# A change to a kernel

A Trainium2 kernel in Tile for eight cores. Each change is traced through the code before it is run; then its result is given, and at the end why.

## The inputs

From the reference program:

~~~python
kernel_name = 'mk_conv_preact_d2_conv_nchw192_d9bba0'
_drawn_inputs = setup_float32
def setup_float32(seed: int = 0):
    np.random.seed(seed)
    _w = jnp.asarray
    def _rec_inputs():
        import jax
        import jax.numpy as jnp
        _gk = jax.random.key(0)
        x = -0.0002221 + 1 * jax.random.normal(jax.random.fold_in(_gk, 1), (8, 192, 128, 128), jnp.float32)
        return x
    x = _rec_inputs()
    def _L0_conv_setup():
        import jax, jax.numpy as jnp
        import numpy as np
        from jax import lax
        DIM = 192
        HEADS = 4
        EPS = 1e-12
        def _l2norm(t):
            n = jnp.sqrt(jnp.sum(t * t, axis=-1, keepdims=True))
            return t / jnp.maximum(n, EPS)
        key = jax.random.key(0)
        k1, k2, k3, k4 = jax.random.split(key, 4)
        b, c, h, w = (8, DIM, 128, 128)
        x = jax.random.normal(k1, (b, c, h, w), dtype=jnp.float32)
        w_qkv = jax.random.normal(k2, (3 * c, c), dtype=jnp.float32) * (1.0 / np.sqrt(c))
        w_dw = jax.random.normal(k3, (3 * c, 1, 3, 3), dtype=jnp.float32) * (1.0 / 3.0)
        temperature = jnp.ones((HEADS, 1, 1), dtype=jnp.float32)
        w_proj = jax.random.normal(k4, (c, c), dtype=jnp.float32) * (1.0 / np.sqrt(c))
        return {'x': x, 'w_qkv': w_qkv, 'w_dw': w_dw, 'temperature': temperature, 'w_proj': w_proj}
    _L0_conv_all = _L0_conv_setup()
    _L0_conv_in = {k: v for k, v in _L0_conv_all.items() if k in ('w_qkv', 'w_dw', 'temperature', 'w_proj', )}
    del _L0_conv_all
    def _L1_conv_setup():
        import jax, jax.numpy as jnp
        import numpy as np
        from jax import lax
        B, C, H, W = (8, 192, 224, 224)
        P = 16
        key = jax.random.key(0)
        k1, k2, k3 = jax.random.split(key, 3)
        X = jax.random.normal(k1, (B, C, H, W), dtype=jnp.float32)
        weights = jax.random.uniform(k2, (C, 1, 1, P), dtype=jnp.float32)
        bias = jax.random.uniform(k3, (C,), dtype=jnp.float32)
        return {'X': X, 'weights': weights, 'bias': bias}
    _L1_conv_all = _L1_conv_setup()
    _L1_conv_in = {k: v for k, v in _L1_conv_all.items() if k in ('weights', 'bias', )}
    del _L1_conv_all
    return {
        "x": x,
        "L0_conv_w_qkv": _L0_conv_in["w_qkv"],
        "L0_conv_w_dw": _L0_conv_in["w_dw"],
        "L0_conv_temperature": _L0_conv_in["temperature"],
        "L0_conv_w_proj": _L0_conv_in["w_proj"],
        "L1_conv_weights": _L1_conv_in["weights"],
        "L1_conv_bias": _L1_conv_in["bias"],
    }
def setup_float32(seed=0):
    import zlib
    import numpy as np
    out = dict(_drawn_inputs(seed))
    spreads = {'L0_conv_temperature': (1.0, 0.2)}
    factors = {}
    for name, (base, spread) in spreads.items():
        noise = np.random.default_rng([zlib.crc32(name.encode()), seed]).standard_normal(out[name].shape)
        drawn = base * np.exp(spread * noise) if base else spread * noise
        out[name] = jnp.asarray(drawn.astype(out[name].dtype))
    for name, factor in factors.items():
        out[name] = (out[name] * factor).astype(out[name].dtype)
    return out
def setup_inputs():
    return {k: jnp.asarray(v).astype(jnp.bfloat16) for k, v in setup_float32(0).items()}
~~~

## The kernel

This version passes the check below.

~~~python
import ml_dtypes
import numpy as np
import concourse.bass as bass
from concourse import mybir
from concourse.libnrt import PhysicalAddress, get_dma_mask_from_physical, logical_to_physical_core_id
BF = mybir.dt.bfloat16
F32 = mybir.dt.float32
ALU = mybir.AluOpType
ACTF = mybir.ActivationFunctionType
AX = mybir.AxisListType
ENG = mybir.EngineType
GROUPS = [list(range(8))]
NB = 8
NR = 16
W = 128
C = 192
XW = 130
def input_shard_spec():
    return {}
class K:
    def __init__(self, tc, ins, outs):
        self.tc, self.nc, self.ins, self.out = tc, tc.nc, ins, outs[0]
        self.load = {"a": 0.0, "d": 0.0}
    def evac(self, out, in_, n):
        a, d = 0.06 + 0.83 * n / 1000, 0.06 + 1.1 * n / 1000
        if self.load["a"] + a <= self.load["d"] + d:
            self.load["a"] += a
            self.nc.scalar.copy(out, in_)
        else:
            self.load["d"] += d
            self.nc.vector.tensor_copy(out=out, in_=in_)
    def rsqrt(self, out, in_):
        self.nc.scalar.activation(out=out, in_=in_, func=ACTF.Ln)
        self.nc.scalar.activation(out=out, in_=out, func=ACTF.Exp, scale=-0.5)
    def const(self, eng, name, arr, dtype=F32):
        nc = self.nc
        arr = np.asarray(arr, dtype=np.float32 if dtype == F32 else ml_dtypes.bfloat16)
        flat = np.ascontiguousarray(arr.reshape(arr.shape[0], -1))
        t = nc.inline_tensor(flat)
        s = self.cp.tile(list(flat.shape), dtype, name=name)
        eng.dma_start(out=s[:], in_=t[:, :])
        return s
    def bank(self):
        return self.pt.tile([128, 512], F32, name="pt")
    def split3(self, name, src, shape):
        nc = self.nc
        o = self.sm.tile(list(shape) + [3], BF, name=name)
        d = self.sm.tile(list(shape), F32, name=name + "d")
        ax = (slice(None),) * len(shape)
        nc.vector.tensor_copy(out=o[ax + (0,)], in_=src)
        nc.vector.tensor_tensor(out=d[:], in0=src, in1=o[ax + (0,)], op=ALU.subtract)
        nc.vector.tensor_copy(out=o[ax + (1,)], in_=d[:])
        nc.vector.tensor_tensor(out=d[:], in0=d[:], in1=o[ax + (1,)], op=ALU.subtract)
        nc.vector.tensor_copy(out=o[ax + (2,)], in_=d[:])
        return o
    def setup_consts(self):
        nc = self.nc
        ch = np.arange(C) // 6
        cA, cB = np.arange(128), 128 + np.arange(128) % 64
        g2 = np.zeros((96, 2, 2, 128))
        for hf in range(2):
            for t, cc in enumerate((cA, cB)):
                g2[:, hf, t, :] = ch[hf * 96:hf * 96 + 96][:, None] == ch[cc][None, :]
        q2 = np.zeros((128, 2, 2, 128))
        for t, ci in enumerate((cA, cB)):
            for u, co in enumerate((cA, cB)):
                q2[:, t, u, :] = ch[ci][:, None] == ch[co][None, :]
        gi = np.arange(96) // 6
        self.Ib = self.const(nc.scalar, "Ib", np.eye(128), BF)
        self.D32 = self.const(nc.sync, "D32", np.tile(np.eye(32), (4, 1)), BF)
        msk = np.ones((8, 96, 2))
        msk[0, :, 0] = 0
        msk[7, :, 1] = 0
        mt = nc.inline_tensor(msk.astype(np.float32))
        self.mask = self.cp.tile([96, 2], F32, name="mask")
        nc.sync.dma_start(out=self.mask[:], in_=mt[bass.ds(self.pid, 1), :, :])
        self.G1 = self.const(nc.sync, "G1", (gi[:, None] == gi[None, :]) / 48.0)
        self.late_consts = lambda: (
            self.const(nc.sync, "If", np.eye(128)),
            self.const(nc.sync, "G2", g2, BF),
            self.const(nc.sync, "Q2", q2, BF),
            self.const(nc.sync, "J", np.eye(128)[::-1], BF))
    def load_weights(self, tmp):
        nc, ins = self.nc, self.ins
        wq, dw = ins["L0_conv_w_qkv"], ins["L0_conv_w_dw"]
        self.wrow = wrow = tmp.tile([96, 6, C], BF, name="wrow")
        self.dwp = dwp = tmp.tile([96, 6, 9], BF, name="dwp")
        for s in range(2):
            nc.scalar.dma_start(out=wrow[48 * s:48 * s + 48, 0:4, :], in_=wq[192 * s:192 * s + 192, :].rearrange("(h i) c -> i h c", h=4))
            nc.scalar.dma_start(out=dwp[48 * s:48 * s + 48, 0:4, :], in_=dw[192 * s:192 * s + 192, :, :, :].rearrange("(h i) o a b -> i h (o a b)", h=4))
        nc.scalar.dma_start(out=wrow[:, 4:6, :], in_=wq[384:576, :].rearrange("(h i) c -> i h c", h=2))
        nc.scalar.dma_start(out=dwp[:, 4:6, :], in_=dw[384:576, :, :, :].rearrange("(h i) o a b -> i h (o a b)", h=2))
    def load_late(self, tmp):
        nc, ins = self.nc, self.ins
        self.wl = tmp.tile([96, 2, 16], BF, name="wl")
        nc.sync.dma_start(out=self.wl[:], in_=ins["L1_conv_weights"][:, :, :, :].rearrange("(t c) a b m -> c t (a b m)", t=2))
        self.wpr = tmp.tile([96, 2, C], BF, name="wpr")
        nc.sync.dma_start(out=self.wpr[:], in_=ins["L0_conv_w_proj"][:, :].rearrange("(t o) c -> o t c", t=2))
        self.tb = tmp.tile([48, 4], BF, name="tb")
        nc.sync.dma_start(out=self.tb[:], in_=ins["L0_conv_temperature"][:, :, :].rearrange("h a b -> (a b h)").partition_broadcast(48))
        self.bb = bb = tmp.tile([128, 2], BF, name="bb")
        self.wt1 = wt = tmp.tile([128, 2, 16], BF, name="wt")
        bi, lw = ins["L1_conv_bias"], ins["L1_conv_weights"]
        for lo, hi, c0, t in ((0, 128, 0, 0), (0, 64, 128, 1), (64, 128, 128, 1)):
            n = hi - lo
            nc.sync.dma_start(out=bb[lo:hi, t:t + 1], in_=bi[c0:c0 + n].rearrange("(p o) -> p o", o=1))
            nc.sync.dma_start(out=wt[lo:hi, t, :], in_=lw[c0:c0 + n, :, :, :].rearrange("c a b m -> c (a b m)"))
        self.If, self.G2, self.Q2, self.J = self.late_consts()
    def setup_fills(self):
        nc = self.nc
        self.S = self.tmp.tile([128, 6, 3, 3, 7], BF, name="S")
        nc.gpsimd.memset(self.S[:], 0.0)
        self.U = []
        for n in range(3):
            u = self.cp.tile([128, 3, 5, 130], BF, name=f"U{n}")
            nc.gpsimd.memset(u[:].rearrange("p i k w -> p (i k) w")[:, :, 0:130:129], 0.0)
            self.U.append(u)
        self.XA, self.XB = [], []
        for n in range(2):
            for lst, rows, nm in ((self.XA, NR, "XA"), (self.XB, NR // 2, "XB")):
                u = self.cp.tile([128, rows, XW], BF, name=f"{nm}{n}")
                nc.gpsimd.memset(u[:, :, 128:130], 1.0)
                lst.append(u)
        self.onesf = self.cp.tile([128, 128], F32, name="onesf")
        nc.gpsimd.memset(self.onesf[:], 1.0)
        self.WpT = self.cp.tile([96, 4, C], BF, name="WpT")
        nc.gpsimd.memset(self.WpT[:], 0.0)
        self.Apad = []
        for n in range(2):
            a = self.cp.tile([96, 4, 96], BF, name=f"Apad{n}")
            nc.gpsimd.memset(a[:], 0.0)
            self.Apad.append(a)
    def setup_wt(self):
        nc = self.nc
        self.WT = []
        for hf in range(2):
            t = self.cp.tile([96, 576], BF, name=f"WT{hf}")
            for lo, hi in ((0, 4), (4, 6)):
                ps = self.bank()
                for hh in range(lo, hi):
                    nc.tensor.matmul(ps[0:96, (hh - lo) * 96:(hh - lo) * 96 + 96], lhsT=self.wrow[:, hh, hf * 96:hf * 96 + 96], rhs=self.Ib[0:96, 0:96], start=(hh == lo), stop=True, skip_group_check=True)
                nc.vector.tensor_copy(out=t[:, lo * 96:hi * 96], in_=ps[0:96, 0:(hi - lo) * 96])
            self.WT.append(t)
    def setup_band(self):
        nc, tmp, S = self.nc, self.tmp, self.S
        rp = self.bank()
        sel = tmp.tile([96, 3, 4, 32], BF, name="sel")
        nc.gpsimd.tensor_copy(out=sel[:], in_=self.Ib[0:96, 0:96].rearrange("p (i c) -> p i c", i=3).unsqueeze(2).broadcast_to([96, 3, 4, 32]))
        for i in range(3):
            nc.tensor.matmul(rp[:, i * 54:(i + 1) * 54], lhsT=sel[:, i].rearrange("p j c -> p (j c)"), rhs=self.dwp[:].rearrange("p h t -> p (h t)"), start=(i == 0), stop=True, skip_group_check=True)
        rps = tmp.tile([128, 162], BF, name="rps")
        nc.vector.tensor_copy(out=rps[:], in_=rp[:, 0:162])
        rv = rps[:].rearrange("p (i h a k) -> p h i a k", i=3, h=6, a=3)
        for j in range(4):
            for ky in range(3):
                nc.gpsimd.tensor_copy(out=S[32 * j:32 * j + 32, :, :, :, j + 2 - ky], in_=rv[32 * j:32 * j + 32, :, :, ky, :])
        nc.gpsimd.tensor_copy(out=S[0:32, :, :, :, 6], in_=rv[0:32, :, :, 2, :])
        self.band = self.cp.tile([128, 18, 3, 7, 32], BF, name="band")
        self.bv = self.band[:].rearrange("p g k j c -> p (g k j) c")
        self.sv = S[:].rearrange("p h i k j -> p (h i k j)")
    def setup_late(self):
        nc = self.nc
        for h2 in range(2):
            ps = self.bank()
            for hl in range(2):
                h = 2 * h2 + hl
                for t in range(2):
                    o = hl * C + t * 96
                    nc.tensor.matmul(ps[0:48, o:o + 96], lhsT=self.wpr[:, t, 48 * h:48 * h + 48], rhs=self.Ib[0:96, 0:96], start=(hl == 0 and t == 0), stop=True, skip_group_check=True)
            nc.vector.tensor_copy(out=self.WpT[0:48, 2 * h2:2 * h2 + 2, :].rearrange("p h o -> p (h o)"), in_=ps[0:48, 0:2 * C])
        self.temp = self.cp.tile([48, 4], F32, name="temp")
        nc.gpsimd.tensor_copy(out=self.temp[:], in_=self.tb[:])
        self.bias = self.cp.tile([128, 2], F32, name="bias")
        nc.gpsimd.tensor_copy(out=self.bias[:], in_=self.bb[:])
        self.tsum = self.cp.tile([128, 2], F32, name="tsum")
        nc.vector.tensor_reduce(out=self.tsum[:], in_=self.wt1[:], axis=AX.X, op=ALU.add)
        nc.vector.tensor_scalar(out=self.tsum[:], in0=self.tsum[:], scalar1=-8.0, scalar2=None, op0=ALU.mult)
    def band_chunk(self, n, eng):
        sl = slice(63 * n, 63 * n + 63)
        eng.tensor_tensor(out=self.bv[:, sl, :], in0=self.D32[:].unsqueeze(1).broadcast_to([128, 63, 32]), in1=self.sv[:, sl].unsqueeze(2).broadcast_to([128, 63, 32]), op=ALU.mult)
    def setup_circ_seq(self, tmp):
        nc, wl = self.nc, self.wl
        d = tmp.tile([96, 2, 256], BF, name="dseq")
        for t in range(2):
            nc.gpsimd.tensor_copy(out=d[:, t, 7:127].rearrange("p (m k) -> p m k", k=8), in_=wl[:, t, 1:16].unsqueeze(2).broadcast_to([96, 15, 8]))
        nc.gpsimd.tensor_copy(out=d[:, :, 0:7], in_=wl[:, :, 0:1].broadcast_to([96, 2, 7]))
        nc.gpsimd.tensor_copy(out=d[:, :, 127:128], in_=wl[:, :, 0:1])
        nc.gpsimd.tensor_copy(out=d[:, :, 128:256], in_=d[:, :, 0:128])
        self.dD = nc.dram_tensor("circ_seq", [C, 256], BF)
        nc.sync.dma_start(out=self.dD[:, :].rearrange("(t c) i -> c t i", t=2), in_=d[:])
    def setup_circ(self, k):
        nc = self.nc
        t = self.late.tile([128, 32, 128], BF, name=f"circ{k}")
        for a in range(2):
            nc.sync.dma_start(out=t[:, 16 * a:16 * a + 16, :], in_=bass.AP(self.dD[:, :].tensor, (32 * k + 16 * a) * 256, [[1, 128], [256, 16], [1, 128]]))
        self.circ.append(t)
    def gn1_stats(self, s, mid=None, n=4):
        nc, xr = self.nc, s["xr"]
        pl = self.sm.tile([96, 2, 2], F32, name="pl", bufs=2)
        bs = self.sm.tile([96, 4, 6], F32, name="bs")
        mv = self.sm.tile([96, 2], F32, name="mv")
        ac = self.sm.tile([96, 2, 4], F32, name="ac")
        for c in range(4):
            nc.vector.bn_stats(out=bs[:, c, :], in_=xr[:, 0, 1 + 4 * c:5 + 4 * c, :].rearrange("p r w -> p (r w)"))
        nc.vector.bn_aggr(out=mv[:], in_=bs[:])
        for c in range(n):
            for k, f in ((0, ACTF.Identity), (1, ACTF.Square)):
                m = NR // n
                jk = self.jp.tile([96, m * W], BF, name="jk")
                nc.scalar.activation(out=jk[:], in_=xr[:, 1, 1 + m * c:1 + m * c + m, :].rearrange("p r w -> p (r w)"), func=f, scale=1.0 if k == 0 else (NR * W) ** -0.5, accum_out=ac[:, k, c:c + 1])
        nc.vector.tensor_copy(out=pl[:, 0, 0:1], in_=mv[:, 0:1])
        nc.vector.tensor_tensor(out=pl[:, 0, 1:2], in0=mv[:, 0:1], in1=mv[:, 0:1], op=ALU.mult)
        nc.vector.tensor_tensor(out=pl[:, 0, 1:2], in0=pl[:, 0, 1:2], in1=mv[:, 1:2], op=ALU.add)
        if mid is not None:
            mid()
        nc.vector.tensor_reduce(out=pl[:, 1, :], in_=ac[:, :, 0:n], axis=AX.X, op=ALU.add)
        nc.vector.tensor_scalar(out=pl[:, 1, 0:1], in0=pl[:, 1, 0:1], scalar1=1.0 / (NR * W), scalar2=None, op0=ALU.mult)
        self.load["d"] += 3.0
        self.load["a"] += 4.0
        s["pl"] = pl[:].rearrange("p t s -> p (t s)")
    def item_e(self, s):
        s["EA"] = self.sm.tile([96, 8, 4], F32, name="EA")
        return s["EA"][:], s["pl"], "R p f -> S p R f"
    def gn1_coef(self, s):
        nc, sm, b = self.nc, self.sm, s["b"]
        e4 = sm.tile([96, 2, 2], F32, name="e4")
        nc.vector.tensor_reduce(out=e4[:].rearrange("p t s -> p (t s)"), in_=s["EA"][:].rearrange("p r f -> p f r"), axis=AX.X, op=ALU.add)
        ps = self.bank()
        nc.tensor.matmul(ps[0:96, 0:4], lhsT=self.G1[:], rhs=e4[:].rearrange("p t s -> p (t s)"), start=True, stop=True)
        MR = sm.tile([96, 2, 2], F32, name="MR", bufs=3)
        nc.vector.tensor_copy(out=MR[:].rearrange("p t s -> p (t s)"), in_=ps[0:96, 0:4])
        var = sm.tile([96, 2], F32, name="var")
        nc.vector.tensor_tensor(out=var[:], in0=MR[:, :, 0], in1=MR[:, :, 0], op=ALU.mult)
        nc.vector.tensor_tensor(out=var[:], in0=MR[:, :, 1], in1=var[:], op=ALU.subtract)
        nc.vector.tensor_scalar(out=var[:], in0=var[:], scalar1=1e-5, scalar2=None, op0=ALU.add)
        self.rsqrt(MR[:, :, 1], var[:])
        s["MR"] = MR
    def gn1_const(self, s):
        nc, MR = self.nc, s["MR"]
        m3 = self.split3("m3", MR[:, :, 0], [96, 2])
        ps = self.bank()
        for t in range(2):
            for hf in range(2):
                o = (hf * 2 + t) * 128
                nc.tensor.matmul(ps[:, 3 * t:3 * t + 3], lhsT=self.G2[:, o:o + 128], rhs=m3[:, hf, :], start=(hf == 0 and t == 0), stop=(hf == 1), skip_group_check=True)
        MB = self.sm.tile([128, 2], F32, name="MB", bufs=4)
        nc.vector.tensor_reduce(out=MB[:], in_=ps[:, 0:6].rearrange("p (t n) -> p t n", t=2), axis=AX.X, op=ALU.add)
        nc.vector.tensor_scalar(out=MB[:], in0=MB[:], scalar1=1.0 / 6.0, scalar2=None, op0=ALU.mult)
        nc.vector.tensor_tensor(out=MB[:], in0=MB[:], in1=self.bias[:], op=ALU.add)
        s["MB"] = MB
    def load_x(self, b):
        nc, x = self.nc, self.ins["x"]
        xr = self.xp.tile([96, 2, 18, W], BF, name="xr")
        src = x[b, :, :, :].rearrange("(t c) h w -> c t h w", t=2)
        nc.sync.dma_start(out=xr[:, :, 1:17, :], in_=src[:, :, bass.ds(self.y0, NR), :])
        nc.sync.dma_start(out=xr[:, :, 0, :], in_=src[:, :, bass.ds(self.ytop, 1), :].rearrange("c t h w -> c t (h w)"))
        nc.sync.dma_start(out=xr[:, :, 17, :], in_=src[:, :, bass.ds(self.ybot, 1), :].rearrange("c t h w -> c t (h w)"))
        return xr
    def center(self, s):
        nc, b, xr = self.nc, s["b"], s["xr"]
        wt = []
        for hf in range(2):
            t = self.wp.tile([96, 576], BF, name=f"wt{hf}")
            nc.vector.tensor_scalar(out=t[:], in0=self.WT[hf][:], scalar1=s["MR"][:, hf, 1:2], scalar2=None, op0=ALU.mult)
            wt.append(t)
        xc = self.xcp.tile([96, 2, 18, W], BF, name="xc")
        for hf in range(2):
            m = s["MR"][:, hf, 0:1]
            nc.vector.tensor_scalar(out=xc[:, hf, 1:17, :], in0=xr[:, hf, 1:17, :], scalar1=m, scalar2=None, op0=ALU.subtract)
            for y, t in ((0, 0), (17, 1)):
                nc.vector.tensor_scalar(out=xc[:, hf, y, :], in0=xr[:, hf, y, :], scalar1=m, scalar2=self.mask[:, t:t + 1], op0=ALU.subtract, op1=ALU.mult)
        self.load["d"] += 4
        s["xc"], s["wt"] = xc, wt
    def one(self, s, hh):
        nc, xc, wt = self.nc, s["xc"], s["wt"]
        U = self.U[hh % 3]
        xm = [xc[:, hf, 1:17, :].rearrange("c (k j) w -> c j k w", j=4) for hf in range(2)]
        for i in range(3):
            P = self.pu.tile([128, 512], F32, name="pu")
            col = slice(hh * 96 + 32 * i, hh * 96 + 32 * i + 32)
            for hf in range(2):
                for j in range(4):
                    nc.tensor.matmul(P[32 * j:32 * j + 32, :], lhsT=wt[hf][:, col], rhs=xm[hf][:, j], start=(hf == 0), stop=(hf == 1), tile_position=(0, 32 * j))
            self.evac(U[:, i, 0:4, 1:129], P[:].rearrange("p (k w) -> p k w", k=4), 512)
        PH = self.pu.tile([128, 512], F32, name="pu")
        for i in range(3):
            col = slice(hh * 96 + 32 * i, hh * 96 + 32 * i + 32)
            for hf in range(2):
                for j in range(4):
                    nc.tensor.matmul(PH[32 * j:32 * j + 32, i * W:(i + 1) * W], lhsT=wt[hf][:, col], rhs=xc[:, hf, 0 if j == 3 else 17, :], start=(hf == 0 and i == 0), stop=(hf == 1), tile_position=(0, 32 * j), skip_group_check=True)
        self.evac(U[:, :, 4, 1:129], PH[:, 0:384].rearrange("p (i w) -> p i w", i=3), 384)
    def dw(self, s, hh, fill):
        nc = self.nc
        U = self.U[hh % 3]
        sT = self.sp.tile([128, NR, 96], BF, name="sT")
        s["sT", hh] = sT
        for i in range(3):
            g = 3 * hh + i
            T = self.bank()
            Tr = T[:].rearrange("p (r c) -> p r c", r=NR)
            first = True
            for kx in range(3):
                for blk in range(4):
                    r0 = 4 * blk - 1
                    lo, hi = max(r0, 0), min(r0 + 6, NR)
                    nc.tensor.matmul(T[:, lo * 32:hi * 32], lhsT=U[:, i, blk, kx:kx + W], rhs=self.band[:, g, kx, lo - r0:hi - r0, :], start=first, stop=False, skip_group_check=True)
                    first = False
                nc.tensor.matmul(Tr[:, 0:NR:NR - 1, :], lhsT=U[:, i, 4, kx:kx + W], rhs=self.band[:, g, kx, 5:7, :], start=False, stop=(kx == 2), skip_group_check=True)
            self.evac(sT[:, :, 32 * i:32 * i + 32], Tr, 512)
            fill(4 * hh + i)
    def gram(self, s, hh):
        nc, sT = self.nc, s.pop(("sT", hh))
        if hh < 4:
            if hh == 0:
                s["Gs"] = self.sm.tile([96, 196], F32, name="Gs")
            G = self.bank()
            for r in range(NR):
                nc.tensor.matmul(G[0:96, 0:96], lhsT=sT[:, r, :], rhs=sT[:, r, :], start=(r == 0), stop=(r == NR - 1))
            Gs = s["Gs"]
            nc.vector.tensor_copy(out=Gs[:, hh * 48:hh * 48 + 48], in_=G[0:96, 48:96])
            Gd = self.sm.tile([96, 96], F32, name="Gd0")
            nc.vector.tensor_tensor(out=Gd[:], in0=G[0:96, 0:96], in1=self.If[0:96, 0:96], op=ALU.mult)
            nc.vector.tensor_reduce(out=Gs[:, 192 + hh:193 + hh], in_=Gd[:], axis=AX.X, op=ALU.add)
            self.load["d"] += 0.5
        else:
            if hh == 4:
                s["vc"] = self.vp.tile([96, 2, NR, W], BF, name="vc")
            for q in range(4):
                V = self.bank()
                for r in range(4):
                    nc.tensor.matmul(V[0:96, r * W:(r + 1) * W], lhsT=sT[:, 4 * q + r, :], rhs=self.Ib[:], start=(r == 0), stop=True, skip_group_check=True)
                self.evac(s["vc"][:, hh - 4, 4 * q:4 * q + 4, :].rearrange("p r w -> p (r w)"), V[0:96, :], 512)
    def dummy(self):
        d = self.sm.tile([8, 16], F32, name="EAd")
        return d[:], self.onesf[0:1, 0:16], "R p f -> S (R p) f"
    def item_g(self, s):
        s["GA"] = self.gp.tile([96, 8, 196], F32, name="GA")
        return s["GA"][:], s["Gs"][:], "R p f -> S p R f"
    def item_s(self, s):
        s["SA"] = self.sm.tile([128, 8, 4], F32, name="SA")
        return s["SA"][:], s["s4"], "R p f -> S p R f"
    def exchange(self, items, send=None):
        shared = [d for d, _, _ in items]
        if send is not None:
            shared += [g[:, :, :] for g in self.gat[send["b"]]]
        with self.tc.collective(replica_groups=GROUPS, shared_outs=shared, sems=len(items) + (3 if send is not None else 0)) as cc:
            inc = [cc.remote_dma_broadcast_einops(dst, src, remote_sem=sem, repeat=pattern) for sem, (dst, src, pattern) in zip(cc.sems, items)]
            for sem, n, (dst, _, _) in zip(cc.sems, inc, items):
                cc.wait_inc(sem, n, acquire=[dst])
            if send is not None:
                self.send_out(cc, cc.sems[-3:], send, not items)
    def send_out(self, cc, sems, s, own_barrier):
        nc, b = self.nc, s["b"]
        gat, FT = self.gat[b], s["FT"]
        for arm in self.tc.SwitchCoreId([ENG.Pool, ENG.SP], n=256):
            r = arm.logical % 8
            base = arm.logical - r
            def phys(q):
                return PhysicalAddress.from_phys(logical_to_physical_core_id(base + q, arm.node_id_4), node_id=arm.node_id_4)
            if r != 0:
                t = phys(0)
                for g, F, sem in zip(gat, FT, sems):
                    cc.remote_dma(g[r, :, :], F[:], remote_sem=sem, pid=t.pnc, routing_id=t.rid, dma_engine_mask=get_dma_mask_from_physical(arm.pa.phys, t.phys))
            else:
                if own_barrier:
                    cc.wait_entry_barrier(synchronizes=[g[:, :, :] for g in gat])
                n = sum(get_dma_mask_from_physical(phys(q).phys, arm.pa.phys).bit_count() for q in range(1, 8))
                o = self.out[b, :, :, :].rearrange("c (r h) w -> c r (h w)", r=8)
                for k, (g, F, sem) in enumerate(zip(gat, FT, sems)):
                    if k < 2:
                        parts = [(slice(0, 128), slice(0, 128), slice(1024 * k, 1024 * k + 1024))]
                    else:
                        parts = [(slice(64 * a, 64 * a + 64), slice(128, 192), slice(1024 * a, 1024 * a + 1024)) for a in range(2)]
                    for ps, cs, fs in parts:
                        nc.sync.dma_start(out=o[cs, 0, fs], in_=F[ps, :])
                    cc.wait_inc(sem, n, acquire=[g[:, :, :]])
                    for ps, cs, fs in parts:
                        nc.sync.dma_start(out=o[cs, 1:8, fs], in_=g[1:8, ps, :].rearrange("r p f -> p r f"))
    def attn_a(self, s):
        nc, b, sm = self.nc, s["b"], self.sm
        Gt = sm.tile([96, 196], F32, name="Gt")
        nc.vector.tensor_reduce(out=Gt[:], in_=s["GA"][:].rearrange("p r f -> p f r"), axis=AX.X, op=ALU.add)
        rn = sm.tile([96, 4], F32, name="rn")
        nc.vector.tensor_scalar(out=rn[:], in0=Gt[:, 192:196], scalar1=1e-24, scalar2=None, op0=ALU.max)
        self.rsqrt(rn[:], rn[:])
        Gd = sm.tile([96, 4, 48], F32, name="Gd")
        nc.vector.tensor_tensor(out=Gd[:], in0=rn[:].unsqueeze(2).broadcast_to([96, 4, 48]), in1=self.If[0:96, 48:96].unsqueeze(1).broadcast_to([96, 4, 48]), op=ALU.mult)
        ps = self.bank()
        nc.tensor.matmul(ps[0:48, 0:192], lhsT=self.onesf[0:96, 0:48], rhs=Gd[:].rearrange("p h n -> p (h n)"), start=True, stop=True)
        nc.vector.tensor_tensor(out=rn[0:48, :], in0=rn[0:48, :], in1=self.temp[:], op=ALU.mult)
        lg = sm.tile([48, 4, 48], F32, name="lg")
        nc.vector.tensor_tensor(out=lg[:], in0=Gt[0:48, 0:192].rearrange("p (h n) -> p h n", h=4), in1=rn[0:48, :].unsqueeze(2).broadcast_to([48, 4, 48]), op=ALU.mult)
        nc.vector.tensor_tensor(out=lg[:], in0=lg[:], in1=ps[0:48, 0:192].rearrange("p (h n) -> p h n", h=4), op=ALU.mult)
        mx = sm.tile([48, 4], F32, name="mx")
        nc.vector.tensor_reduce(out=mx[:], in_=lg[:], axis=AX.X, op=ALU.max)
        nc.vector.tensor_tensor(out=lg[:], in0=lg[:], in1=mx[:].unsqueeze(2).broadcast_to([48, 4, 48]), op=ALU.subtract)
        nc.scalar.activation(out=lg[:], in_=lg[:], func=ACTF.Exp)
        nc.vector.tensor_reduce(out=mx[:], in_=lg[:], axis=AX.X, op=ALU.add)
        nc.vector.reciprocal(out=mx[:], in_=mx[:])
        A = self.Apad[b % 2]
        for p in range(2):
            nc.vector.tensor_tensor(out=A[0:48, p::2, 48 * p:48 * p + 48], in0=lg[:, p::2, :], in1=mx[:, p::2].unsqueeze(2).broadcast_to([48, 2, 48]), op=ALU.mult)
        s["A"] = A
        self.load["d"] += 5
    def attn_b(self, s):
        nc, A, b = self.nc, s["A"], s["b"]
        MT = self.sm.tile([96, 2, C], BF, name="MT")
        pm = self.bank()
        for h in range(4):
            nc.tensor.matmul(pm[0:96, (h // 2) * C:(h // 2) * C + C], lhsT=A[:, h, :], rhs=self.WpT[:, h, :], start=(h == 0), stop=(h % 2 == 1), skip_group_check=True)
        nc.vector.tensor_copy(out=MT[:].rearrange("p t o -> p (t o)"), in_=pm[0:96, 0:2 * C])
        s["MT"] = MT
        s["XA"], s["XB"] = self.XA[b % 2], self.XB[b % 2]
        self.load["d"] += 0.5
    def x1t(self, s, r2):
        nc, xc, vc, MT = self.nc, s["xc"], s["vc"], s["MT"]
        ps = self.bank()
        for rr in range(2):
            r = 2 * r2 + rr
            for hf in range(2):
                o = rr * C + hf * 96
                nc.tensor.matmul(ps[:, o:o + 96], lhsT=xc[:, hf, 1 + r, :], rhs=self.Ib[0:96, 0:96], start=(rr == 0 and hf == 0), stop=False, skip_group_check=True)
            for hf in range(2):
                nc.tensor.matmul(ps[:, rr * C:rr * C + C], lhsT=vc[:, hf, r, :], rhs=MT[:, hf, :], start=False, stop=(hf == 1), skip_group_check=True)
        pv = ps[:, 0:2 * C].rearrange("p (r c) -> p r c", r=2)
        a, h = divmod(2 * r2, 8)
        self.evac(s["XA"][:, 2 * r2:2 * r2 + 2, 0:128], pv[:, :, 0:128], 256)
        self.evac(s["XB"][:, h:h + 2, 64 * a:64 * a + 64], pv[:, :, 128:192], 128)
    def stats(self, s, t):
        nc, sm = self.nc, self.sm
        X, rows = (s["XA"], NR) if t == 0 else (s["XB"], NR // 2)
        ps = self.bank()
        for r in range(rows):
            nc.tensor.matmul(ps[:, 0:129], lhsT=X[:, r, 0:128], rhs=X[:, r, 0:129], start=(r == 0), stop=(r == rows - 1))
        if t == 0:
            s["s4t"] = sm.tile([128, 2, 2], F32, name="s4")
            s["s4"] = s["s4t"][:].rearrange("p t s -> p (t s)")
        s4 = s["s4t"]
        dg = sm.tile([128, 128], F32, name="dg")
        nc.vector.tensor_tensor(out=dg[:], in0=ps[:, 0:128], in1=self.If[:], op=ALU.mult)
        nc.vector.tensor_copy(out=s4[:, t, 0:1], in_=ps[:, 128:129])
        nc.vector.tensor_reduce(out=s4[:, t, 1:2], in_=dg[:], axis=AX.X, op=ALU.add)
        self.load["d"] += 0.45
    def coef(self, s):
        nc, sm, b = self.nc, self.sm, s["b"]
        st = sm.tile([128, 4], F32, name="st")
        nc.vector.tensor_reduce(out=st[:], in_=s["SA"][:].rearrange("p r f -> p f r"), axis=AX.X, op=ALU.add)
        s3 = self.split3("s3", st[:], [128, 4])
        ps = self.bank()
        for u in range(2):
            for t in range(2):
                o = (t * 2 + u) * 128
                nc.tensor.matmul(ps[:, u * 6:u * 6 + 6], lhsT=self.Q2[:, o:o + 128], rhs=s3[:, 2 * t:2 * t + 2, :].rearrange("p s n -> p (s n)"), start=(t == 0 and u == 0), stop=(t == 1), skip_group_check=True)
        mm = sm.tile([128, 2, 2], F32, name="mm")
        nc.vector.tensor_reduce(out=mm[:].rearrange("p t s -> p (t s)"), in_=ps[:, 0:12].rearrange("p (t n) -> p t n", n=3), axis=AX.X, op=ALU.add)
        nc.vector.tensor_scalar(out=mm[:], in0=mm[:], scalar1=1.0 / (6 * W * W), scalar2=None, op0=ALU.mult)
        sr = sm.tile([128, 2], F32, name="sr")
        so = sm.tile([128, 2], F32, name="so")
        nc.vector.tensor_tensor(out=sr[:], in0=mm[:, :, 0], in1=mm[:, :, 0], op=ALU.mult)
        nc.vector.tensor_tensor(out=sr[:], in0=mm[:, :, 1], in1=sr[:], op=ALU.subtract)
        nc.vector.tensor_scalar(out=sr[:], in0=sr[:], scalar1=1e-5, scalar2=None, op0=ALU.add)
        self.rsqrt(sr[:], sr[:])
        nc.vector.tensor_tensor(out=so[:], in0=mm[:, :, 0], in1=self.tsum[:], op=ALU.mult)
        nc.vector.tensor_tensor(out=so[:], in0=so[:], in1=sr[:], op=ALU.mult)
        nc.vector.tensor_tensor(out=so[:], in0=so[:], in1=s["MB"][:], op=ALU.add)
        s["sr"], s["so"] = sr, so
        self.load["d"] += 1.5
    def l1(self, s, k):
        nc, XA, XB = self.nc, s["XA"], s["XB"]
        if k == 0:
            s["OT"] = self.big.tile([128, NR, 128], BF, name="OT")
            s["OB"] = self.big.tile([128, 8, 2, 64], BF, name="OB")
        OT, OB = s["OT"], s["OB"]
        L = self.bank()
        xb = XB[:, :, 0:128].rearrange("p h (a c) -> p a h c", a=2)
        for c in range(32):
            x = XA[:, :, 32 * k + c] if k < 4 else xb[:, :, :, 32 * (k - 4) + c]
            nc.tensor.matmul(L[:, c * NR:c * NR + NR], lhsT=self.circ[k][:, c, :], rhs=x, start=(c == 0), stop=True, skip_group_check=True)
        Lv = L[:].rearrange("p (c h) -> p h c", h=NR)
        if k < 4:
            self.evac(OT[:, :, 32 * k:32 * k + 32], Lv, 512)
        else:
            self.evac(OB[:, :, :, 32 * (k - 4):32 * (k - 4) + 32].rearrange("p h a c -> p a h c"), Lv.rearrange("p (a h) c -> p a h c", a=2), 512)
    def final(self, s, q):
        nc = self.nc
        if q == 0:
            s["FT"] = [self.fp.tile([128, 1024], BF, name=f"FT{n}") for n in range(3)]
        t = 0 if q < 4 else 1
        Fp, Xp = self.bank(), self.bank()
        O, X, h0 = (s["OT"][:], s["XA"], 4 * q) if q < 4 else (s["OB"][:].rearrange("p h a c -> p h (a c)"), s["XB"], 4 * (q - 4))
        for r in range(4):
            nc.tensor.matmul(Fp[:, r * W:(r + 1) * W], lhsT=O[:, h0 + r, :], rhs=self.J[:], start=(r == 0), stop=True, skip_group_check=True)
        for r in range(4):
            nc.tensor.matmul(Xp[:, r * W:(r + 1) * W], lhsT=X[:, h0 + r, 0:128], rhs=self.Ib[:], start=(r == 0), stop=True, skip_group_check=True)
        Fa = self.fap.tile([128, 512], F32, name="Fa")
        nc.scalar.activation(out=Fa[:], in_=Fp[:], func=ACTF.Identity, scale=s["sr"][:, t:t + 1], bias=s["so"][:, t:t + 1])
        nc.vector.tensor_tensor(out=s["FT"][q // 2][:, (q % 2) * 512:(q % 2) * 512 + 512], in0=Xp[:], in1=Fa[:], op=ALU.add)
        self.load["a"] += 0.48
        self.load["d"] += 0.62
    def run(self):
        from contextlib import ExitStack
        tc, nc = self.tc, self.nc
        nc.scalar.preload_act_table_set("natural_log_exp_and_others")
        pid = nc.sync.partition_id()
        self.pid = pid
        self.y0 = pid * NR
        self.ytop = ((pid + 7) % 8) * NR + (NR - 1)
        self.ybot = ((pid + 1) % 8) * NR
        self.gat = [[nc.dram_tensor(f"gat{b}_{n}", [8, 128, 1024], BF) for n in range(3)] for b in range(NB)]
        with ExitStack() as es:
            def pool(name, bufs, **kw):
                return es.enter_context(tc.tile_pool(name=name, bufs=bufs, **kw))
            PS = bass.MemoryType.PSUM
            self.cp = pool("cp", 1)
            self.pu = pool("pu", 4, space=PS)
            self.pt = pool("pt", 4, space=PS)
            self.xp = pool("xp", 2)
            self.xcp = pool("xcp", 2)
            self.wp = pool("wp", 2)
            self.vp = pool("vp", 1)
            self.sp = pool("sp", 3)
            self.sm = pool("sm", 1)
            st = {b: dict(b=b) for b in range(NB)}
            self.late = pool("late", 1)
            self.circ = []
            with tc.tile_pool(name="tmp", bufs=1) as tmp, tc.manual_schedule(engines={ENG.PE, ENG.DVE, ENG.Activation, ENG.Pool}):
                self.tmp = self.jp = tmp
                st[0]["xr"] = self.load_x(0)
                self.setup_consts()
                self.load_weights(tmp)
                self.setup_fills()
                st[1]["xr"] = self.load_x(1)
                self.load_late(tmp)
                self.gn1_stats(st[0], self.setup_wt, 1)
                self.setup_band()
                self.exchange([self.item_e(st[0])])
                self.gn1_coef(st[0])
                self.center(st[0])
                self.band_chunk(0, nc.vector)
                self.setup_circ_seq(tmp)
                self.band_chunk(1, nc.gpsimd)
                self.band_chunk(2, nc.gpsimd)
                self.one(st[0], 0)
                self.setup_late()
                self.gn1_const(st[0])
                self.one(st[0], 1)
                self.gn1_stats(st[1])
                self.exchange([self.item_e(st[1])])
                self.band_chunk(3, nc.gpsimd)
                self.band_chunk(4, nc.gpsimd)
                self.band_chunk(5, nc.gpsimd)
            self.gp = pool("gp", 1)
            self.jp = pool("jp", 1)
            self.big = pool("big", 1)
            self.fp = pool("fp", 2)
            self.fap = pool("fap", 2)
            with tc.manual_schedule(engines={ENG.PE}):
                for k in range(NB):
                    s, n = st[k], st.get(k + 1)
                    def fill(slot):
                        self.filler(st, k, slot)
                    if k + 2 < NB:
                        st[k + 2]["xr"] = self.load_x(k + 2)
                    if k == 0:
                        for c in range(6):
                            self.setup_circ(c)
                    for hh in range(6):
                        self.dw(s, hh, fill)
                        if hh + 2 < 6:
                            self.one(s, hh + 2)
                        elif n is not None:
                            self.one(n, hh - 4)
                        self.gram(s, hh)
                        fill(4 * hh + 3)
                        if hh == 3:
                            self.exchange([self.item_g(s)])
                for slot in range(24):
                    self.filler(st, NB, slot)
                self.exchange([], st[NB - 1])
    def filler(self, st, k, slot):
        p, s, n, nn = st.get(k - 1), st.get(k), st.get(k + 1), st.get(k + 2)
        if p is not None:
            if slot == 0:
                self.attn_b(p)
            elif 1 <= slot <= 4:
                self.x1t(p, 2 * slot - 2)
                self.x1t(p, 2 * slot - 1)
            elif slot in (5, 6):
                self.stats(p, slot - 5)
                if slot == 6:
                    self.exchange([self.item_s(p)])
            elif 7 <= slot <= 12:
                self.l1(p, slot - 7)
            elif slot == 13:
                self.coef(p)
            elif 14 <= slot <= 19:
                self.final(p, slot - 14)
        if s is None:
            return
        if slot == (14 if k == 0 else 4) and n is not None:
            self.gn1_coef(n)
        if slot == (15 if k == 0 else 8) and n is not None:
            self.gn1_const(n)
        if slot == 6 and nn is not None:
            self.gn1_stats(nn)
        if slot == 17 and n is not None:
            self.center(n)
        if slot == 20 and (nn is not None or p is not None):
            self.exchange([self.item_e(nn) if nn is not None else self.dummy()], p)
        if slot == 22:
            self.attn_a(s)
def kernel(tc, ins, outs):
    K(tc, ins, outs).run()
~~~

## The check

Each version is built for the chip and then run in the instruction-level simulator with its race detector on. The run must end, and the outputs must be finite and agree with the reference within bounds. A version can fail by a data race, a semaphore race, a deadlock, NaN or inf, wrong values, a read of memory that it has not written, or a refusal by the build. The simulator fills memory that was never written with NaN and refuses most reads of bytes that still belong to an earlier tile. Tile gives a tile its slot at its first write; tiles of one tag take their slots in the order in which the code first writes them, while other ready work may be reordered; a deadlock over slots is found when the kernel is built. The race detector takes semaphore waits and drains, with what follows from them, as order. Queue order serves between TensorE's matmuls and transposes, except in the row-tile case below; on another engine it does not order a compute instruction's write after an earlier compute instruction's read, whatever the distance. It also counts as data races, when nothing orders them, two engines on one PSUM bank and 32-partition quadrant, reads included; two matmuls from different row tiles of one tiling mode into one bank and quadrant; and two Pool instructions in which different Q7 cores both read or both write the same 16 partitions, the cores being counted from each operand's start partition. A wait on an engine's compute instruction covers its earlier compute instructions. Most reads of SBUF or PSUM bytes last written under another tensor's name are refused, padding included.

## Change 1, to the kernel above

~~~diff
--- before.py
+++ after.py
@@ -115,6 +115,8 @@
             u = self.cp.tile([128, 3, 5, 130], BF, name=f"U{n}")
             nc.gpsimd.memset(u[:].rearrange("p i k w -> p (i k) w")[:, :, 0:130:129], 0.0)
             self.U.append(u)
+        self.Uv = self.cp.tile([96, 18, 130], BF, name="Uv")
+        nc.gpsimd.memset(self.Uv[:, :, 0:130:129], 0.0)
         self.XA, self.XB = [], []
         for n in range(2):
             for lst, rows, nm in ((self.XA, NR, "XA"), (self.XB, NR // 2, "XB")):
@@ -148,6 +150,8 @@
         nc.gpsimd.tensor_copy(out=sel[:], in_=self.Ib[0:96, 0:96].rearrange("p (i c) -> p i c", i=3).unsqueeze(2).broadcast_to([96, 3, 4, 32]))
         for i in range(3):
             nc.tensor.matmul(rp[:, i * 54:(i + 1) * 54], lhsT=sel[:, i].rearrange("p j c -> p (j c)"), rhs=self.dwp[:].rearrange("p h t -> p (h t)"), start=(i == 0), stop=True, skip_group_check=True)
+        self.vtap = self.cp.tile([96, 9], F32, name="vtap")
+        nc.gpsimd.tensor_copy(out=self.vtap[:], in_=self.dwp[:, 5, :])
         rps = tmp.tile([128, 162], BF, name="rps")
         nc.vector.tensor_copy(out=rps[:], in_=rp[:, 0:162])
         rv = rps[:].rearrange("p (i h a k) -> p h i a k", i=3, h=6, a=3)
@@ -273,7 +277,7 @@
         s["xc"], s["wt"] = xc, wt
     def one(self, s, hh):
         nc, xc, wt = self.nc, s["xc"], s["wt"]
-        U = self.U[hh % 3]
+        U = self.U[(5 * s["b"] + hh) % 3]
         xm = [xc[:, hf, 1:17, :].rearrange("c (k j) w -> c j k w", j=4) for hf in range(2)]
         for i in range(3):
             P = self.pu.tile([128, 512], F32, name="pu")
@@ -291,7 +295,7 @@
         self.evac(U[:, :, 4, 1:129], PH[:, 0:384].rearrange("p (i w) -> p i w", i=3), 384)
     def dw(self, s, hh, fill):
         nc = self.nc
-        U = self.U[hh % 3]
+        U = self.U[(5 * s["b"] + hh) % 3]
         sT = self.sp.tile([128, NR, 96], BF, name="sT")
         s["sT", hh] = sT
         for i in range(3):
@@ -323,13 +327,35 @@
             nc.vector.tensor_reduce(out=Gs[:, 192 + hh:193 + hh], in_=Gd[:], axis=AX.X, op=ALU.add)
             self.load["d"] += 0.5
         else:
-            if hh == 4:
-                s["vc"] = self.vp.tile([96, 2, NR, W], BF, name="vc")
+            s["v0"] = self.vp.tile([96, NR, W], BF, name="v0")
             for q in range(4):
                 V = self.bank()
                 for r in range(4):
                     nc.tensor.matmul(V[0:96, r * W:(r + 1) * W], lhsT=sT[:, 4 * q + r, :], rhs=self.Ib[:], start=(r == 0), stop=True, skip_group_check=True)
-                self.evac(s["vc"][:, hh - 4, 4 * q:4 * q + 4, :].rearrange("p r w -> p (r w)"), V[0:96, :], 512)
+                self.evac(s["v0"][:, 4 * q:4 * q + 4, :].rearrange("p r w -> p (r w)"), V[0:96, :], 512)
+    def vone(self, s, u):
+        nc, xc, wt = self.nc, s["xc"], s["wt"]
+        y0, n = 4 * u, min(4, 18 - 4 * u)
+        ps = self.bank()
+        for hf in range(2):
+            nc.tensor.matmul(ps[0:96, 0:n * W], lhsT=wt[hf][:, 480:576], rhs=xc[:, hf, y0:y0 + n, :].rearrange("p r w -> p (r w)"), start=(hf == 0), stop=(hf == 1))
+        self.evac(self.Uv[:, y0:y0 + n, 1:129], ps[0:96, 0:n * W].rearrange("p (r w) -> p r w", w=W), n * W)
+    def vdw(self, s, ch, taps):
+        nc = self.nc
+        if ch == 0 and 0 in taps:
+            s["v1"] = self.v1p.tile([96, NR, W], BF, name="v1")
+        acc = s["v1"][:, 8 * ch:8 * ch + 8, :]
+        for t in taps:
+            ky, kx = divmod(t, 3)
+            src = self.Uv[:, 8 * ch + ky:8 * ch + ky + 8, kx:kx + W]
+            if t == 0:
+                nc.scalar.activation(out=acc, in_=src, func=ACTF.Identity, scale=self.vtap[:, 0:1])
+            else:
+                tv = self.tvp.tile([96, 8, W], BF, name="tv")
+                nc.scalar.activation(out=tv[:], in_=src, func=ACTF.Identity, scale=self.vtap[:, t:t + 1])
+                nc.vector.tensor_tensor(out=acc, in0=acc, in1=tv[:], op=ALU.add)
+                self.load["d"] += 0.67
+            self.load["a"] += 0.95
     def dummy(self):
         d = self.sm.tile([8, 16], F32, name="EAd")
         return d[:], self.onesf[0:1, 0:16], "R p f -> S (R p) f"
@@ -413,7 +439,7 @@
         s["XA"], s["XB"] = self.XA[b % 2], self.XB[b % 2]
         self.load["d"] += 0.5
     def x1t(self, s, r2):
-        nc, xc, vc, MT = self.nc, s["xc"], s["vc"], s["MT"]
+        nc, xc, vc, MT = self.nc, s["xc"], (s["v0"], s["v1"]), s["MT"]
         ps = self.bank()
         for rr in range(2):
             r = 2 * r2 + rr
@@ -421,7 +447,7 @@
                 o = rr * C + hf * 96
                 nc.tensor.matmul(ps[:, o:o + 96], lhsT=xc[:, hf, 1 + r, :], rhs=self.Ib[0:96, 0:96], start=(rr == 0 and hf == 0), stop=False, skip_group_check=True)
             for hf in range(2):
-                nc.tensor.matmul(ps[:, rr * C:rr * C + C], lhsT=vc[:, hf, r, :], rhs=MT[:, hf, :], start=False, stop=(hf == 1), skip_group_check=True)
+                nc.tensor.matmul(ps[:, rr * C:rr * C + C], lhsT=vc[hf][:, r, :], rhs=MT[:, hf, :], start=False, stop=(hf == 1), skip_group_check=True)
         pv = ps[:, 0:2 * C].rearrange("p (r c) -> p r c", r=2)
         a, h = divmod(2 * r2, 8)
         self.evac(s["XA"][:, 2 * r2:2 * r2 + 2, 0:128], pv[:, :, 0:128], 256)
@@ -518,6 +544,7 @@
             self.xcp = pool("xcp", 2)
             self.wp = pool("wp", 2)
             self.vp = pool("vp", 1)
+            self.v1p = pool("v1p", 2)
             self.sp = pool("sp", 3)
             self.sm = pool("sm", 1)
             st = {b: dict(b=b) for b in range(NB)}
@@ -537,20 +564,20 @@
                 self.gn1_coef(st[0])
                 self.center(st[0])
                 self.band_chunk(0, nc.vector)
-                self.setup_circ_seq(tmp)
                 self.band_chunk(1, nc.gpsimd)
-                self.band_chunk(2, nc.gpsimd)
                 self.one(st[0], 0)
                 self.setup_late()
                 self.gn1_const(st[0])
                 self.one(st[0], 1)
                 self.gn1_stats(st[1])
                 self.exchange([self.item_e(st[1])])
+                self.setup_circ_seq(tmp)
+                self.band_chunk(2, nc.gpsimd)
                 self.band_chunk(3, nc.gpsimd)
                 self.band_chunk(4, nc.gpsimd)
-                self.band_chunk(5, nc.gpsimd)
             self.gp = pool("gp", 1)
             self.jp = pool("jp", 1)
+            self.tvp = pool("tvp", 3)
             self.big = pool("big", 1)
             self.fp = pool("fp", 2)
             self.fap = pool("fap", 2)
@@ -564,50 +591,59 @@
                     if k == 0:
                         for c in range(6):
                             self.setup_circ(c)
-                    for hh in range(6):
+                    for hh in range(5):
                         self.dw(s, hh, fill)
-                        if hh + 2 < 6:
+                        if hh == 3:
+                            self.gram(s, hh)
+                            self.exchange([self.item_g(s)])
+                        if hh < 3:
                             self.one(s, hh + 2)
                         elif n is not None:
-                            self.one(n, hh - 4)
-                        self.gram(s, hh)
+                            self.one(n, hh - 3)
+                        if hh != 3:
+                            self.gram(s, hh)
                         fill(4 * hh + 3)
-                        if hh == 3:
-                            self.exchange([self.item_g(s)])
-                for slot in range(24):
+                for slot in range(20):
                     self.filler(st, NB, slot)
                 self.exchange([], st[NB - 1])
     def filler(self, st, k, slot):
         p, s, n, nn = st.get(k - 1), st.get(k), st.get(k + 1), st.get(k + 2)
         if p is not None:
-            if slot == 0:
+            if slot == 1:
                 self.attn_b(p)
-            elif 1 <= slot <= 4:
-                self.x1t(p, 2 * slot - 2)
-                self.x1t(p, 2 * slot - 1)
-            elif slot in (5, 6):
-                self.stats(p, slot - 5)
-                if slot == 6:
+            elif 2 <= slot <= 5:
+                self.x1t(p, 2 * slot - 4)
+                self.x1t(p, 2 * slot - 3)
+            elif slot in (6, 7):
+                self.stats(p, slot - 6)
+                if slot == 7:
                     self.exchange([self.item_s(p)])
-            elif 7 <= slot <= 12:
-                self.l1(p, slot - 7)
+            elif 8 <= slot <= 11:
+                for m in ((0,), (1, 2), (3,), (4, 5))[slot - 8]:
+                    self.l1(p, m)
             elif slot == 13:
                 self.coef(p)
             elif 14 <= slot <= 19:
                 self.final(p, slot - 14)
         if s is None:
             return
-        if slot == (14 if k == 0 else 4) and n is not None:
+        if slot < 5:
+            self.vone(s, slot)
+        if 3 <= slot <= 7:
+            self.vdw(s, 0, range(9)[2 * slot - 6:2 * slot - 4])
+        if 8 <= slot <= 12:
+            self.vdw(s, 1, range(9)[2 * slot - 16:2 * slot - 14])
+        if slot == (9 if k == 0 else 5) and n is not None:
             self.gn1_coef(n)
-        if slot == (15 if k == 0 else 8) and n is not None:
+        if slot == (10 if k == 0 else 9) and n is not None:
             self.gn1_const(n)
-        if slot == 6 and nn is not None:
+        if slot == 8 and nn is not None:
             self.gn1_stats(nn)
-        if slot == 17 and n is not None:
+        if slot == 11 and n is not None:
             self.center(n)
-        if slot == 20 and (nn is not None or p is not None):
+        if slot == 19 and (nn is not None or p is not None):
             self.exchange([self.item_e(nn) if nn is not None else self.dummy()], p)
-        if slot == 22:
+        if slot == 18:
             self.attn_a(s)
 def kernel(tc, ins, outs):
     K(tc, ins, outs).run()
~~~

### Trace

1. The hunks in order.
 - `setup_fills`: new `Uv` [96,18,130] BF in `cp`, edge columns 0 and 129 zeroed on Pool.
 - `setup_band`: new `vtap` [96,9] F32 in `cp`, copied from `dwp[:,5,:]`.
 - `one`/`dw`: U index becomes `(5*b+hh)%3`.
 - `gram`: `vc` replaced by `v0` (tag v0, `vp`, 1 buffer).
 - New `vone` (tag pt, writes `Uv`) and `vdw` (tags v1 and tv).
 - `x1t`: reads `(v0, v1)`.
 - `run`: pool `v1p` (2) and `tvp` (3) added; `setup_circ_seq` and chunk 2 moved later; chunk 5 dropped; head loop 5 long; G exchange placed before `one(n,0)`.
 - `filler`: slots 0 to 19, nearly every job moved.

2. U rotation. Let g = 5b+hh. `dw` reads U[g%3]. The following `one` writes g+2: `one(s,hh+2)` for hh 0..2, and `one(n,hh-3)` for hh 3,4, giving 5(b+1)+0 and +1. Setup writes g=0,1. At b=1, hh=0, `dw` reads U[2], which `one(n,0)` wrote at g=5. This closes.

3. Band. `sv` has 6·3·3·7 = 378 columns, 63 per chunk, and one chunk is one head. Chunks 0..4 cover g indices 0..14, and `dw` uses `3*hh+i` up to 14. Chunk 5 (head 5) has no reader left. Chunk 2 is still written in setup, before `dw(s,2)`. This closes.

4. `vone`. u=0..3 write rows 0-15 with n=4 (512 columns, one bank); u=4 gives y0=16, n=2, rows 16-17. lhsT is `wt[hf][:,480:576]`, 96 columns, and output partitions are 0-95. start is at hf 0 and stop at hf 1. `xc` rows 0..17 all come from `center`, with halo rows masked. `Uv` columns 0 and 129 come from the memset, and columns 1..128 from `evac`. Every byte has a writer.

5. `vdw`. Row half 0 runs at slots 3..7 with taps (0,1),(2,3),(4,5),(6,7),(8); half 1 does the same at 8..12. At slot 3, half 0 reads rows ky..ky+7, at most row 9, written by u=0..2 at slots 0..2. Half 1 reads rows 8..17; u=4 ran at slot 4. The next item's `vone(0)` comes after slot 12, and Tile tracks that WAR. Could the taps be of the wrong channel? `dwp[:,4:6,:]` loads 384:576 as "(h i)", so index 5 holds channels 480..575, matching `wt` columns 480:576. Output row r takes `Uv` row r+ky and column w+kx, the 3x3 stencil. The ACT operand `vtap[:,t:t+1]` is a [96,1] F32 pointer scale, which is legal. Nine terms rounded in bf16 cost accuracy, but a fraction of a percent only.

6. `tv` has 3 buffers, each written by ACT and read by the next DVE add, so no cycle forms. v1 of s is first written at slot 3 while `x1t(p)` reads v1 of p through slot 5; two buffers hold both. v0 is written in `gram(s,4)` and read at slots 2..5 of the next item, before the next `gram(·,4)`. One buffer suffices.

7. Moved jobs. `center(n)` at slot 11 precedes `one(n,0)` after `dw(s,3)`. Its `xc` slot belonged to p, last read by `x1t(p)` at slot 5. `wt` of s is still held in the second buffer. `gn1_coef(n)` is at slot 5 (9 for k=0), after the EA exchange at slot 19 of the earlier item or in setup. `gn1_const` at 9/10 follows. MB holds p, s and n, within 4 buffers. `gn1_stats(nn)` at 8 reads the `xr` loaded at the start of k.

8. Attention and sending. The G exchange follows `gram(s,3)`, after which `attn_a` is at 18 and `attn_b` at 1. SA is exchanged at 7 and read at 13. l1 covers 0; 1,2; 3; 4,5 at slots 8..11. `final` is at 14..19, and the send at 19 comes after `final(p,5)` in the same filler. Last pass: slots 0..19 with s None, then `exchange([], st[7])`. Every core runs the same sequence. This closes.

9. `setup_circ_seq` moved behind the second exchange. `dseq` and `wl` are in `tmp`, still open, and `dD` is written before `setup_circ` reads it at k=0. This closes.

10. SBUF space: growth is not small. `Uv` is 18·130·2 = 4680, `vtap` 36, v pools 4096+8192 against 8192 (+4096), `tvp` 3·2048 = 6144. Total growth is 14956 bytes per partition. Partition count does not shrink a reservation, so the whole must be added.
 - `cp`: constants 256+64+8+384+512+1024+1024+256 = 3528; U 11700; XA 8320; XB 4160; onesf 512; WpT 1536; Apad 1536; WT 2304; band 18·3·7·32·2 = 24192; temp, bias, tsum 32; Uv and vtap 4716. Sum 62536.
 - `xp` 2·9216 = 18432; `xcp` 18432; `wp` 4608; `vp` 4096; `v1p` 8192; `sp` 9216. Running total 125512.
 - `sm`: Gs 784, Gt 784, Gd 768, lg 768, MT 768, dg 512, Gd0 384, EA 128, SA 128, and small ones 492. Sum 5516, running 131028.
 - `late`: six circ tiles of 32·128·2 = 8192, 49152. Running 180180.

11. On top of that there are two phases. Setup: `tmp` is wrow 2304, dwp 108, wl 64, wpr 768, tb/bb/wt 76, S 756, sel 768, rps 324, dseq 1024, jk 4096, total 10288, giving 190468. Main: `gp` 6272, `jp` 1024, `tvp` 6144, `big` 4096+2048, `fp` 6·2048 = 12288, `fap` 4096, total 35968, giving 216148 bytes.

12. Is 216148 within the limit? The Trainium skill's SBUF page gives 224 KiB active less 16 KiB for descriptor scratch, about 208 KiB, which is 212992 bytes. The sum exceeds it by 3156 bytes before any padding of small tiles, which only adds. Could any part not be live together? `late`, `cp`, `xp`, `v1p` and the main pools are all open in the main loop, and only `tmp` closes. The band was not shrunk though head 5 is unused. Before the change the total is 201192, which fits. The suspicion stands: the last pools, `fp` or `fap`, find no room.

13. PSUM: `pu` 4 + `pt` 4 = 8 banks, unchanged.

14. Weighing: dataflow, slots and exchanges all close. The riskiest new access is the reuse of `Uv`, closed by the slot order 12 before 0. The one fault found is space, and it is met at build on every schedule. The remaining doubt is whether the scratch is really withheld in full, since the limit is given as approximate. The forecast is a build refusal for lack of SBUF.

Verdict before the run: the build refuses it (chance of passing: 36 in 100).

### Result

The version was refused by the build.

~~~text
ValueError: Not enough space for pool "fap" with 4 kb per partition, max_allocated=0 in MemoryType.SB. There was 0.15625 kb per partition left
Pool allocated at kernel.py:610
~~~

## Trying a fix

Steps 10 to 12 found this fault: `fap` asks for 4096 bytes and 160 are left, so 3936 are missing. Step 3 shows head 5's band unread; cutting `band` from 18 to 15 groups frees 3·3·7·32·2 = 4032 bytes.

~~~diff
--- before.py
+++ after.py
@@ -160,5 +160,5 @@
                 nc.gpsimd.tensor_copy(out=S[32 * j:32 * j + 32, :, :, :, j + 2 - ky], in_=rv[32 * j:32 * j + 32, :, :, ky, :])
         nc.gpsimd.tensor_copy(out=S[0:32, :, :, :, 6], in_=rv[0:32, :, :, 2, :])
-        self.band = self.cp.tile([128, 18, 3, 7, 32], BF, name="band")
+        self.band = self.cp.tile([128, 15, 3, 7, 32], BF, name="band")
         self.bv = self.band[:].rearrange("p g k j c -> p (g k j) c")
         self.sv = S[:].rearrange("p h i k j -> p (h i k j)")
~~~

The five calls of `band_chunk` fill columns 0 to 314, exactly 15·21, and `dw` reads groups 0 to 14, so no access leaves the smaller tile. With 4192 bytes free, `fap` leaves 96. Both band sizes are multiples of 32, so padding takes none of the gain. The margin is thin but no pool follows. A hidden race, slot cycle or the bf16 sums in `v1` remain possible; the slot order argues against the first two. Chance of passing: 85 in 100.

The patched version passed the check.

The run confirms that 15 groups of `band` free enough for `fap` and that no second fault showed in the check; the patched version was not run on a chip. The patch cures the fault and gives up nothing: no overlap and no part of the change. The code shows another place with unread entries, `S` with its sixth head, but it lies in `tmp`, which is closed before `fap` is opened.

## Why change 1 failed

The rule is that pools open at the same time must fit together in one partition's SBUF, of which the Trainium skill's SBUF page gives about 208 KiB as usable. Before the change the same pools needed 14956 bytes less before padding, so even the full 18 groups of `band` fitted, and all 18 were then read. `for hh in range(5)` and the loss of `band_chunk(5, ...)` left the last three with neither writer nor reader.

On a chip. The build refuses this version, so no program exists and nothing reaches a chip.

The trace in hindsight. The forecast of a build refusal was right, by steps 10 to 12, though the verdict left 36 in 100 for passing. Step 12's 3156 bytes are, as the step itself says, the excess before padding; the message gives a shortage of 3936, which is 780 more. Padding each printed tile to 32 bytes accounts for 620 of these; the other 160 belong to no tile that the code prints. The sums of steps 10 and 11 recount as printed, before padding. The result settles the doubt of step 14 over the scratch: the limit binds. Of the two pools that step 12 suspected, `fap` is the one refused. The dataflow closings of steps 2 to 9 concern code that the patched version shares, and it passed.

To carry over. When a change adds tiles to a nearly full SBUF, add up in bytes every pool open at the same time, small-tile padding included, and look for a table whose entries the same change leaves unused but still allocates at full size.
